# A change to a kernel

A Trainium2 kernel in raw Bass. Each change is traced through the code before it is run; then its result is given, and at the end why.

## The inputs

From the reference program:

~~~python
kernel_name = 'mk_adj_ffn_d2_adj_r2_4f2064'
~~~

The reference program's inputs, by name, type and shape:

~~~text
x: float32 [2048, 512]
adj: float32 [2048, 2048]
L0_gnn_W_seq: float32 [512, 512]
L0_gnn_a1: float32 [32]
L0_gnn_a2: float32 [32]
L0_gnn_W_out: float32 [512, 512]
L0_gnn_b_out: float32 [512]
L0_ffn_gate_w: float32 [512, 8]
L0_ffn_w_gate: float32 [8, 512, 384]
L0_ffn_w_up: float32 [8, 512, 384]
L0_ffn_w_down: float32 [8, 384, 512]
L1_ffn_Wr: float32 [512, 8]
L1_ffn_br: float32 [8]
L1_ffn_W1: float32 [8, 512, 2048]
L1_ffn_b1: float32 [8, 2048]
L1_ffn_W2: float32 [8, 2048, 512]
L1_ffn_b2: float32 [8, 512]
~~~

## The kernel

This version passes the check below. Parts that the changes do not touch are left out, as marked.

~~~python
from contextlib import ExitStack
import concourse.bass as bass
from concourse import mybir
F32 = mybir.dt.float32
F32R = mybir.dt.float32r
BF16 = mybir.dt.bfloat16
U32 = mybir.dt.uint32
I32 = mybir.dt.int32
ALU = mybir.AluOpType
ACT = mybir.ActivationFunctionType
AX = mybir.AxisListType
RMAX = bass.bass_isa.ReduceOp.max
P = 128
N = 2048
D = 512
NT = N // P
KD = D // P
H = 16
DH = D // H
E = 8
TOPK = 2
# ... lines 22 to 29 left out
EPS = 1e-5
# ... lines 31 to 35 left out
def rounds(eng, total, period, step, tail=2):
# ... lines 37 to 43 left out
class Chain:
    def __init__(self, eng, sem, passed=None):
        self.eng, self.sem, self.n, self.off, self.passed = eng, sem, 0, 0, passed
    def link(self, ins):
        self.n += 1
        ins.then_inc(self.sem, 1)
        self.hold()
    def hold(self):
        self.eng.wait_ge(self.sem, self.off + self.n)
        if self.passed is not None:
            self.eng.sem_inc(self.passed, 1)
    def loop(self, i, per_round):
        self.off = i * per_round
# ... lines 57 to 64 left out
    def sb(self, name, shape, dt=F32):
        return self.stack.enter_context(self.nc.sbuf_tensor(f"{self.tag}_{name}", shape, dt))
    def ps(self, name, shape, dt=F32):
        return self.stack.enter_context(self.nc.psum_tensor(f"{self.tag}_{name}", shape, dt))
    def sem(self, name):
        s = self.nc.alloc_semaphore(f"{self.tag}_{name}")
        SPENT.append(s)
        return s
def constants(nc, k):
    with ExitStack() as st:
        c = Ctx(nc, st, "const")
        filled, shaped = c.sem("filled"), c.sem("shaped")
        with nc.Block() as block:
            @block.gpsimd
            def _(pool):
# ... lines 80 to 89 left out
                pool.iota(k.expert_id[:], pattern=[[1, E]], base=0, channel_multiplier=0,
                          allow_small_or_imprecise_dtypes=True).then_inc(shaped, 1)
                pool.iota(k.block_start[:], pattern=[[BR, N // BR]], base=0, channel_multiplier=0,
                          allow_small_or_imprecise_dtypes=True).then_inc(shaped, 1)
                pool.iota(k.block_id[:], pattern=[[1, NB0]], base=0, channel_multiplier=0,
# ... lines 95 to 107 stand in the diff
            @block.vector
            def _(dve):
                ch = Chain(dve, ch_s)
                for n in range(NT):
                    dve.bn_aggr(mv[:, n, :], bn[:, n, :]).then_inc(ch_s, 1)
                ch.n = NT
                dve.wait_ge(ch_s, NT)
# ... lines 115 to 125 stand in the diff
                act.activation(root[:], var[:], ACT.Sqrt).then_inc(root_ready, 1)
def project_heads(nc, k, x_sb, mean, rstd, w_hi, w_lo, seq, s1, s2, adjT, adjT_dram, isolated, iso_row):
    with ExitStack() as st:
        c = Ctx(nc, st, "proj")
        FILL = 4
        xn = c.sb("xn", [P, 2, D])
# ... lines 132 to 145 left out
        with nc.Block() as block:
            @block.sync
            def _(sp):
                def spill(q):
                    sp.dma_start(adjT_dram[512 * q:512 * q + 512, :].rearrange("(t p) n -> p t n", p=P),
                                 adjT[:, 4 * q:4 * q + 4, :]).then_inc(spilled[q], 16)
                spill(3)
                sp.wait_ge(iso_kept, 1)
                sp.dma_start(iso_row.rearrange("a (t p) -> (a t) p", p=P), isoT[:]).then_inc(iso_wrote, 16)
                sp.wait_ge(iso_wrote, 16)
                sp.dma_start(iso[:], iso_row.to_broadcast([P, N])).then_inc(iso_in, 16)
                for q in range(3):
                    spill(q)
                for q in range(4):
                    sp.wait_ge(spilled[q], 16)
            @block.gpsimd
            def _(pool):
                pool.wait_ge(iso_cast, 1)
                for t in range(NT - FILL):
                    if t % 4 == 0:
                        pool.wait_ge(spilled[t // 4], 16)
                    pool.tensor_tensor(adjT[:, t, :], adjT[:, t, :], isob[:], ALU.add).then_inc(filled_p, 1)
            @block.scalar
            def _(act):
# ... lines 170 to 174 left out
                def step(t, u, at, left):
# ... lines 176 to 178 left out
                    act.copy(seq[:, t, :], out[u][:]).then_inc(copied, 1)
# ... lines 180 to 185 left out
            def _(dve):
# ... lines 187 to 189 left out
                def norm(t, u):
                    dve.tensor_scalar(xn[:, u, :], x_sb[:, t, :], mean[:, bass.ds(t, 1)], rstd[:, bass.ds(t, 1)],
                                      ALU.subtract, ALU.mult).then_inc(normed, 1)
# ... lines 193 to 195 left out
                def step(t, v, at, left):
# ... lines 197 to 205 left out
                    if v == 3:
# ... lines 207 to 209 left out
                        dve.tensor_tensor(a_t, a_t, isob[:], ALU.add).then_inc(filled_v, 1)
# ... lines 211 to 242 left out
def transpose_adj(nc, k, adj, adjT, isolated, rowsum, colsum, x, x_sb, bn, W_seq, a1, a2, w, w_hi, w_lo):
    with ExitStack() as st:
# ... lines 245 to 251 left out
        prod = c.sb("prod", [P, KD, H, DH])
        x_in = [c.sem(f"x_in{q}") for q in range(4)]
        cast, turned, kept, ended, stats = (c.sem(x) for x in ("cast", "turned", "kept", "ended", "stats"))
        w_in, halved, w_full, w_high, w_split = (c.sem(x) for x in ("w_in", "halved", "w_full", "w_high", "w_split"))
        passed = c.sem("passed")
        with nc.Block() as block:
            @block.sync
            def _(sp):
                for u in range(2):
                    sp.dma_start(a[:, u, :], adj[u * P:(u + 1) * P, :]).then_inc(loaded[u], 16)
                sp.dma_start(w[:, :, 0:D], W_seq.rearrange("(k p) n -> p k n", p=P)).then_inc(w_in, 16)
                sp.dma_start(a_rows[:, 0, :], a1.rearrange("(a d) -> a d", a=1).to_broadcast([P, DH])).then_inc(w_in, 16)
                sp.dma_start(a_rows[:, 1, :], a2.rearrange("(a d) -> a d", a=1).to_broadcast([P, DH])).then_inc(w_in, 16)
                with sp.Fori(1, NT // 2) as i:
                    for u in range(2):
                        sp.wait_ge(cast, 2 * i + u - 1)
                        sp.sem_inc(passed, 1)
                        sp.dma_start(a[:, u, :], adj[bass.ds((2 * i + u) * P, P), :]).then_inc(loaded[u], 16)
                for q in range(4):
                    sp.dma_start(x_sb[:, 4 * q:4 * q + 4, :],
                                 x[512 * q:512 * q + 512, :].rearrange("(t p) d -> p t d", p=P)).then_inc(x_in[q], 16)
            @block.gpsimd
            def _(pool):
                pool.wait_ge(w_in, 48)
                ch = Chain(pool, halved)
                for m in range(2):
                    for j in range(KD):
                        ch.link(pool.tensor_tensor(prod[:, j], w[:, j, 0:D].rearrange("p (h d) -> p h d", d=DH),
                                                   a_rows[:, m:m + 1, :].to_broadcast([P, H, DH]), ALU.mult))
                    width = DH // 2
                    while width > 1:
                        ch.link(pool.tensor_tensor(prod[:, :, :, 0:width], prod[:, :, :, 0:width],
                                                   prod[:, :, :, width:2 * width], ALU.add))
                        width //= 2
                    ch.link(pool.tensor_tensor(w[:, :, D + m * H:D + (m + 1) * H], prod[:, :, :, 0], prod[:, :, :, 1], ALU.add))
                pool.sem_inc(w_full, 1)
            @block.scalar
            def _(act):
                def cast_rows(t, u, fills):
                    act.wait_ge(loaded[u], 16 * fills)
                    act.wait_ge(turned, START + t - 1)
                    act.activation(ab[:, u, :], a[:, u, :], ACT.Copy, accum_out=rowsum[:, bass.ds(t, 1)]).then_inc(cast, 1)
                def step(t, u, at, left):
                    if left > 1:
                        cast_rows(t + 1, (u + 1) % 2, at(2) + (u + 1) // 2 + 1)
                act.wait_ge(loaded[0], 16)
                act.activation(ab[:, 0, :], a[:, 0, :], ACT.Copy, accum_out=rowsum[:, 0:1]).then_inc(cast, 1)
                rounds(act, NT, 2, step)
                act.wait_ge(w_full, 1)
                act.copy(w_hi[:], w[:]).then_inc(w_high, 1)
            @block.vector
            def _(dve):
                dve.sem_inc(kept, START)
                def step(t, u, at, left):
                    dve.wait_ge(turned, START + t + 1)
                    dve.tensor_copy(adjT[:, :, bass.ds(t * P, P)], turned_ps[u][:]).then_inc(kept, 1)
# ... lines 308 to 314 left out
                for n in range(NT):
                    if n % 4 == 0:
                        dve.wait_ge(x_in[n // 4], 16)
                    dve.bn_stats(bn[:, n, :], x_sb[:, n, :]).then_inc(stats, 1)
            @block.tensor
            def _(pe):
                pe.sem_inc(turned, START)
                def step(t, u, at, left):
                    pe.wait_ge(cast, t + 1)
                    pe.wait_ge(kept, START + t - 1)
                    for j in range(NT):
                        pe.transpose(turned_ps[u][:, j, :], ab[:, u, j * P:(j + 1) * P], k.identb[:])
                    for j in range(NT):
                        mm = pe.matmul(col_ps[:, j:j + 1], ab[:, u, j * P:(j + 1) * P], k.ones[:, 0:1], start=False,
                                       stop=False, skip_group_check=True)
                    mm.then_inc(turned, 1)
                pe.matmul(col_ps[:], k.zerob[:], k.zerob[:, 0:NT], start=True, stop=False, skip_group_check=True)
                rounds(pe, NT, 2, step)
def softmax_factors(nc, k, s1, s2, ea, eb, g, ns2, big_s2, s1_rows, rowsum, colsum, dinv):
    with ExitStack() as st:
# ... lines 335 to 340 left out
        deg, some, root, t = (c.sb(n, [P, NT]) for n in ("deg", "some", "root", "t"))
        s1T_ps = c.ps("s1T_ps", [H, NT, P])
        topped, maxed, difs, turned, kept, wrote = (c.sem(x) for x in ("topped", "maxed", "difs", "turned", "kept", "wrote"))
        ch_s, exps, deg_ready, rooted = c.sem("chain"), c.sem("exps"), c.sem("deg_ready"), c.sem("rooted")
        with nc.Block() as block:
            @block.vector
            def _(dve):
                dve.tensor_reduce(top[:], s2[:].rearrange("p t h -> p h t"), AX.X, ALU.max).then_inc(topped, 1)
                dve.tensor_scalar(ns2[:], s2[:], -1.0, None, ALU.mult).then_inc(ch_s, 1)
                dve.tensor_scalar(big_s2[:], s2[:], BIG, None, ALU.mult).then_inc(ch_s, 1)
# ... lines 351 to 353 left out
                ch = Chain(dve, ch_s)
                ch.n = 2
                dve.wait_ge(ch_s, 2)
                ch.link(dve.tensor_tensor(pos[:], s1[:], mrow, ALU.add))
                dve.tensor_scalar(pos[:], pos[:], 0.0, None, ALU.max).then_inc(difs, 1)
                dve.wait_ge(turned, 1)
                dve.tensor_copy(s1T[:], s1T_ps[:].rearrange("h t p -> h (t p)")).then_inc(kept, 1)
                ch.link(dve.tensor_tensor(deg[:], rowsum[:], colsum[:], ALU.add))
                ch.link(dve.tensor_scalar(deg[:], deg[:], 0.5, 1.0, ALU.mult, ALU.add))
# ... lines 363 to 373 stand in the diff
                pool.wait_ge(topped, 1)
                pool.partition_all_reduce(m[:], top[:], P, RMAX).then_inc(maxed, 1)
            @block.scalar
            def _(act):
                act.wait_ge(difs, 1)
                act.activation(ea[:], dif[:], ACT.Exp).then_inc(exps, 1)
                act.activation(eb[:], dif[:], ACT.Exp, scale=SLOPE).then_inc(exps, 1)
                act.wait_ge(difs, 2)
                act.activation(g[:], pos[:], ACT.Exp, scale=-(1.0 - SLOPE)).then_inc(exps, 1)
                act.wait_ge(deg_ready, 1)
                act.activation(root[:], deg[:], ACT.Sqrt).then_inc(rooted, 1)
            @block.tensor
            def _(pe):
                for n in range(NT):
                    mm = pe.transpose(s1T_ps[:, n, :], s1[:, n, :], k.ident[:])
                mm.then_inc(turned, 1)
            @block.sync
            def _(sp):
                sp.wait_ge(kept, 1)
                sp.dma_start(s1_rows, s1T[:]).then_inc(wrote, 16)
                sp.wait_ge(wrote, 16)
def attention(nc, k, adjT, seq, ea, eb, g, ns2, big_s2, s1_rows, tables):
    HB = NT // 2
    HW = N // 2
# ... lines 398 to 401 left out
    with ExitStack() as st:
# ... lines 403 to 421 left out
        def prepare(ch, h, b):
            v = vals[:].rearrange("p t (w c) -> p t w c", w=2)
            for w, e in ((0, ea), (1, eb)):
                f = e[:, :, bass.ds(h, 1)]
                ch.eng.tensor_tensor(v[:, :, w, 0:DH], seq[:, :, bass.ds(h * DH, DH)],
                                     f.to_broadcast([P, NT, DH]), ALU.mult).then_inc(ch.sem, 1)
                ch.eng.tensor_copy(v[:, :, w, DH:C1], f).then_inc(ch.sem, 1)
# ... lines 429 to 437 left out
        with nc.Block() as block:
            @block.sync
            def _(sp):
# ... lines 441 to 446 left out
                with sp.Fori(1, H // 2) as i:
                    for u in range(2):
# ... lines 449 to 452 left out
                        sp.dma_start(s1_row[:, u, :], s1_rows[bass.ds(2 * i + u, 1), :].to_broadcast([P, N])).then_inc(rows_in[u], 16)
                sp.wait_ge(cleared, 16 * len(tables))
            @block.scalar
            def _(act):
                with act.Fori(0, H // 2) as i:
                    for v in range(4):
                        u, half, n, h = v // 2, v % 2, 4 * i + v, 2 * i + v // 2
                        act.wait_ge(rows_in[u], 16 * (i + 1))
                        for j in range(NT):
                            if j not in STEPPED:
                                continue
                            src = s1_row[:, u, half * HW:(half + 1) * HW]
# ... lines 465 to 471 left out
            def _(pool):
                ch = Chain(pool, ch_p, passed_p)
                pool.wait_ge(parts_ready, 1)
                def head(h, u):
                    pool.wait_ge(mask_used, NT + 2 * NT * h)
                    pool.sem_inc(passed_p, 1)
                    prepare(ch, h + 1, 1 - u)
                    pool.sem_inc(parts_ready, 1)
                with pool.Fori(0, H // 2 - 1) as i:
                    ch.loop(i, 2 * LINKS)
                    head(2 * i, 0)
                    head(2 * i + 1, 1)
                assert ch.n == 2 * LINKS
                ch.off = (H // 2 - 2) * 2 * LINKS
                head(H - 2, 0)
            @block.vector
            def _(dve):
                ch = Chain(dve, ch_v)
                def masks(i, v, js):
# ... lines 491 to 493 left out
                    for j in js:
                        dve.wait_ge(mask_used, n * NT + j + 1)
                        at = adjT[:, j, half * HW:(half + 1) * HW]
                        if j not in STEPPED:
                            dve.scalar_tensor_tensor(out=mask[:, j, :], in0=s1_row[:, u, half * HW:(half + 1) * HW],
                                                     scalar=ns2[:, j, bass.ds(h, 1)], in1=at, op0=ALU.is_gt,
                                                     op1=ALU.mult).then_inc(masked, 1)
                        else:
                            q = STEPPED.index(j)
                            dve.wait_ge(stepped, n * len(STEPPED) + q + 1)
                            dve.tensor_tensor(mask[:, j, :], step[:, q % RD, :], at, ALU.mult).then_inc(masked, 1)
                def combine(i, v):
                    half, n, h = v % 2, 4 * i + v, 2 * i + v // 2
                    dve.wait_ge(mask_used, NT + (n + 1) * NT)
                    dve.tensor_reduce(sums[:], acc[v % 2][:, :, 0:6 * C1].rearrange("p b (s c) -> p b c s", s=3),
                                      AX.X, ALU.add).then_inc(acc_free, 1)
# ... lines 510 to 557 left out
    k.before = c.sb("before", [P, P], BF16)
# ... lines 559 to 565 left out
def project_out(nc, k, hid, x_dram, W_out, b_out, x_sb, bn):
    with ExitStack() as st:
# ... lines 568 to 581 left out
        passed, stats = c.sem("passed"), c.sem("stats")
        turned, high, low, summed = c.sem("turned"), c.sem("high"), c.sem("low"), c.sem("summed")
        staged, biased, negated, exped, added = c.sem("staged"), c.sem("biased"), c.sem("negated"), c.sem("exped"), c.sem("added")
        with nc.Block() as block:
            @block.sync
            def _(sp):
                sp.dma_start(w[:], W_out.rearrange("(k p) n -> p k n", p=P)).then_inc(loaded, 16)
                sp.dma_start(bias[:], b_out.rearrange("(a d) -> a d", a=1).to_broadcast([P, D])).then_inc(loaded, 16)
                for q in range(4):
                    sp.dma_start(x_sb[:, 4 * q:4 * q + 4, :],
                                 x_dram[512 * q:512 * q + 512, :].rearrange("(t p) d -> p t d", p=P)).then_inc(x_in, 16)
            @block.gpsimd
            def _(pool):
                def step(t, u, at, left):
                    pool.wait_ge(turned, START + t - 1)
                    pool.sem_inc(passed, 1)
                    pool.tensor_copy(tile[:, u, :], hid[:, t, :]).then_inc(staged, 1)
                for t in range(2):
                    pool.tensor_copy(tile[:, t, :], hid[:, t, :]).then_inc(staged, 1)
                with pool.Fori(1, NT // 2) as i:
                    for u in range(2):
                        step(2 * i + u, u, None, None)
# ... lines 604 to 675 left out
def route(nc, k, tag, x_sb, mean, rstd, W_r, b_r, xn, put_at, get_from, weight, block_expert, table=None, spill=None):
    capped = block_expert is None
    GROUPS = [slice(0, 2), slice(2, 4)] + [slice(n, n + 4) for n in range(4, NT, 4)]
    NG = len(GROUPS)
    G = max(g.stop - g.start for g in GROUPS)
    group_of = [g for g, tiles in enumerate(GROUPS) for _ in range(tiles.start, tiles.stop)]
    with ExitStack() as st:
# ... lines 683 to 712 left out
        loaded, stored, normed, turned, copied, scored, score_kept, backed = (
            c.sem(x) for x in ("loaded", "stored", "normed", "turned", "copied", "scored", "score_kept", "backed"))
        chosen_s, ranked, placed, put, gapped, exped, ch_s = (
# ... lines 716 to 718 left out
        with nc.Block() as block:
            @block.sync
            def _(sp):
                sp.dma_start(w[:], W_r.rearrange("(k p) e -> p k e", p=P)).then_inc(loaded, 16)
                if b_r is not None:
                    sp.dma_start(bias[:], b_r.rearrange("(a d) -> a d", a=1).to_broadcast([P, E])).then_inc(loaded, 16)
                if spill is not None:
                    for q in range(4):
                        sp.dma_start(spill[512 * q:512 * q + 512, :].rearrange("(t p) d -> p t d", p=P),
                                     x_sb[:, 4 * q:4 * q + 4, :]).then_inc(stored, 16)
                    sp.wait_ge(stored, 64)
            if capped:
                @block.gpsimd
                def _(pool):
                    for g in range(NG):
                        pool.wait_ge(placed, g + 1)
                        dispatch(pool, xn, put_at, table, put, members(g))
                    pool.wait_ge(put, SENT)
# ... lines 737 to 753 left out
            def _(pe):
# ... lines 755 to 769 left out
                def rank(g):
                    pe.wait_ge(chosen_s, g + 1)
                    tiles = GROUPS[g]
                    pe.matmul(rank_ps[:, tiles, :], k.before[:], sel[:, tiles, :], start=True, stop=True)
                    pe.matmul(total_ps[:, tiles, :], k.ones[:], sel[:, tiles, :], start=True, stop=True).then_inc(ranked, 1)
# ... lines 775 to 779 left out
                pe.wait_ge(loaded, 16 if b_r is None else 32)
# ... lines 781 to 785 left out
            def _(dve):
                for n in range(NT):
                    dve.tensor_scalar(xn[:, n, :], x_sb[:, n, :], mean[:, n:n + 1], rstd[:, n:n + 1],
                                      ALU.subtract, ALU.mult).then_inc(normed, 1)
# ... lines 790 to 797 left out
                def choose(g):
                    tiles = GROUPS[g]
# ... lines 800 to 804 left out
                    for n in members(g):
                        dve.max(best[:, n, :], logits[:, n, :]).then_inc(ch_s, 1)
                    ch.n += len(members(g))
                    ch.hold()
                    for n in members(g):
                        dve.max_index(best_id[:, n, :], best[:, n, :], logits[:, n, :]).then_inc(ch_s, 1)
# ... lines 811 to 813 left out
                    for q in range(TOPK):
                        dve.tensor_tensor(hot[q][:, tiles, :], spread(k.expert_id[:], len(members(g))),
                                          chosen[:, tiles, q:q + 1].to_broadcast([P, len(members(g)), E]), ALU.is_equal).then_inc(ch_s, 1)
                    ch.n += TOPK
                    ch.hold()
                    dve.tensor_tensor(sel[:, tiles, :], hot[0][:, tiles, :], hot[1][:, tiles, :], ALU.add).then_inc(chosen_s, 1)
                def rank(g):
                    tiles = GROUPS[g]
# ... lines 822 to 825 left out
                def pick(out, values, tiles):
                    for q in range(TOPK):
                        dve.tensor_tensor(t[q][:, tiles, :], hot[q][:, tiles, :], values[:, tiles, :], ALU.mult).then_inc(ch_s, 1)
                    ch.n += TOPK
                    ch.hold()
                    for q in range(TOPK):
                        dve.tensor_reduce(out[:, q, tiles], t[q][:, tiles, :], AX.X, ALU.add).then_inc(ch_s, 1)
                    ch.n += TOPK
                    ch.hold()
                def place(tiles):
# ... lines 836 to 841 left out
                    if not capped:
                        dve.tensor_copy(get_from[:, :, tiles], slot[:, :, tiles]).then_inc(placed, 1)
                        dve.tensor_copy(put_at[:, :, tiles], slot[:, :, tiles]).then_inc(placed, 1)
# ... lines 845 to 847 left out
                    ch.link(dve.tensor_tensor(far[:, :, tiles], far[:, :, tiles], slot[:, :, tiles], ALU.add))
                    dve.tensor_copy(put_at[:, :, tiles], far[:, :, tiles]).then_inc(placed, 1)
                    ch.link(dve.tensor_copy(get_from[:, :, tiles], slot[:, :, tiles]))
# ... lines 851 to 856 left out
                if not capped:
                    ch.link(dve.tensor_tensor(cmp[:], before_tile[:, NT:NT + 1, :].rearrange("p a e -> p e a").to_broadcast([P, E, N // BR]),
                                              k.block_start[:].rearrange("p (a t) -> p a t", a=1).to_broadcast([P, E, N // BR]), ALU.is_gt))
                    ch.link(dve.tensor_reduce(blocks[:], cmp[:], AX.X, ALU.add))
                    ch.link(dve.memset(ends[:, 0:1], 0.0))
                    for e in range(E):
                        ch.link(dve.tensor_tensor(ends[:, e + 1:e + 2], ends[:, e:e + 1], blocks[:, e:e + 1], ALU.add))
                    ch.link(dve.tensor_tensor(cmpb[:], spread(ends[:, 1:E + 1], NB0),
                                              k.block_id[:].rearrange("p (b a) -> p b a", a=1).to_broadcast([P, NB0, E]), ALU.is_le))
                    ch.link(dve.tensor_reduce(blk[:], cmpb[:], AX.X, ALU.add))
                    ch.link(dve.tensor_scalar(block_expert[:], blk[:], float(E - 1), None, ALU.min))
                    ch.link(dve.tensor_scalar(ends[:], ends[:], float(BR), None, ALU.mult))
                    place(slice(0, NT))
                dve.wait_ge(exped, 1)
                ch.link(dve.tensor_scalar(gap[:], tail[:], 1.0, None, ALU.add))
                ch.link(dve.reciprocal(weight[:, 0, :], gap[:]))
                ch.link(dve.tensor_tensor(weight[:, 1, :], weight[:, 0, :], tail[:], ALU.mult))
                if capped:
                    ch.link(dve.tensor_tensor(weight[:], weight[:], kept[:], ALU.mult))
def dispatch(pool, xn, put_at, table, put, tiles):
    for n in tiles:
        for q in range(TOPK):
# ... lines 879 to 920 stand in the diff
    with ExitStack() as st:
        c = Ctx(nc, st, "moe0")
        x, y = xn[:, 0:4, :], xn[:, 4:6, :]
        put = c.sem("put")
# ... lines 925 to 940 left out
        stored = [c.sem(f"stored{u}") for u in range(2)]
# ... lines 942 to 948 left out
        with nc.Block() as block:
            @block.sync
            def _(sp):
                sp.sem_inc(stored[0], 16)
                sp.sem_inc(stored[1], 16)
                def load_rows(p, r):
                    sp.dma_start(x[:, 2 * r:2 * r + 2, :], table[bass.ds(p * BR, BR), :].rearrange("(s q) d -> q s d", q=P)).then_inc(x_in[r], 16)
                def load_weights(p, r):
                    ex = sp.value_load(block_expert[0:1, bass.ds(p, 1)], min_val=0, max_val=E - 1)
                    for dst, src in zip(raws[r], (w_gate, w_up, w_down)):
                        sp.dma_start(dst[:], src[bass.ds(ex, 1), :, :].rearrange("a (k q) i -> q (a k) i", q=P)).then_inc(w_in[r], 16)
                def store(b, u):
                    sp.wait_ge(evac, b + 1)
                    sp.sem_inc(passed_s, 1)
                    sp.dma_start(returned[bass.ds(b * P, P), :], y[:, u, :]).then_inc(stored[u], 16)
# ... lines 964 to 984 left out
                for u in range(2):
                    sp.wait_ge(stored[u], 16 * (NB0 + 1))
            @block.gpsimd
            def _(pool):
                dispatch(pool, xn, put_at, table, put, range(NT))
                pool.wait_ge(put, SENT)
# ... lines 991 to 1054 left out
            def _(dve):
# ... lines 1056 to 1061 left out
                def gate_up(b, v):
                    dve.wait_ge(gated, b + 1)
                    dve.tensor_tensor(h[v % 2][:], sg[:, v % 2, :], u_ps[v % 2][:, 0:I0], ALU.mult).then_inc(hidden, 1)
# ... lines 1065 to 1070 left out
                def step(b, v, at, left):
# ... lines 1072 to 1077 left out
                    dve.wait_ge(stored[u], 16 * (at(2) + v // 2 + 1))
# ... lines 1079 to 1083 left out
                for n in range(3):
                    split_w(0, 0, n)
                split_x(0, 0)
                gate_up(0, 0)
                split_x(1, 1)
# ... lines 1089 to 1098 stand in the diff
        at = c.sb("at", [P, R, HW], BF16)
        s = [c.sb(f"s{r}", [P, HW], F32R) for r in range(R)]
        acc = [c.ps(f"acc{b}", [P, D]) for b in range(HB)]
# ... lines 1102 to 1113 stand in the diff
                for half in range(2):
                    for j in range(NT):
                        if half or j >= R:
# ... lines 1117 to 1132 stand in the diff
                    if j >= R:
                        dve.wait_ge(low, j - R + 1)
                        dve.wait_ge(kept, j - R + 1)
                    dve.tensor_scalar(z_tile(j), src[:, j, :], mean[:, j:j + 1], z_scale[:, j:j + 1],
                                      ALU.subtract, ALU.mult).then_inc(made, 1)
                def finish(half):
# ... lines 1139 to 1185 stand in the diff
            def _(pe):
                pe.sem_inc(used, R)
                pe.sem_inc(read, HB)
                with pe.Fori(0, 2) as half:
                    for j in range(NT):
                        pe.wait_ge(built, half * NT + j + 1)
                        pe.wait_ge(low, j + 1)
                        for b in range(HB):
# ... lines 1194 to 1196 left out
                            pe.matmul(acc[b][:], lhs, z_hi[:, j, :], start=(j == 0), stop=False)
                            mm = pe.matmul(acc[b][:], lhs, z_lo[:, j, :], start=False, stop=(j == NT - 1))
# ... lines 1199 to 1204 left out
def experts_mlp(nc, k, x_sb, table, W1, b1, W2, b2, returned, x_from):
    MC = D // P
    NC = HID // 512
    R = 4
    with ExitStack() as st:
# ... lines 1210 to 1230 left out
        up, act_done, h_high, h_low, down, y_done, stored = (
            c.sem(n) for n in ("up", "act_done", "h_high", "h_low", "down", "y_done", "stored"))
        passed_s, passed_p = c.sem("passed_sp"), c.sem("passed_pool")
        x_back = c.sem("x_back")
        with nc.Block() as block:
            @block.sync
            def _(sp):
                sp.sem_inc(stored, 16)
                sp.dma_start(b1_rows[:], b1.rearrange("e (m p) -> (e m) p", p=P)).then_inc(b1_in, 16)
                def chunk(e, n):
                    src = W1[bass.ds(e, 1), :, n * 512:(n + 1) * 512] if n < NC else \
                        W2[bass.ds(e, 1), (n - NC) * 512:(n - NC + 1) * 512, :]
                    sp.dma_start(raw[:, n % R], src.rearrange("a (k p) i -> p (a k) i", p=P)).then_inc(raw_in[n % R], 16)
                def store(e):
                    sp.wait_ge(y_done, START + CT * (e + 1))
                    sp.sem_inc(passed_s, 1)
                    sp.dma_start(returned[bass.ds(e * CAP, CAP), :].rearrange("(s p) d -> p s d", p=P), y[:]).then_inc(stored, 16)
                def rows(e):
                    sp.dma_start(x[:], table[bass.ds(e * CAP, CAP), :].rearrange("(s p) d -> p s d", p=P)).then_inc(x_in, 16)
# ... lines 1250 to 1272 left out
                sp.wait_ge(stored, 16 * (E + 1))
                sp.wait_ge(x_back, 64)
            @block.tensor
            def _(pe):
# ... lines 1277 to 1309 left out
                def expert(e, last):
# ... lines 1311 to 1313 left out
                    for n in range(NC):
                        down_chunk(e, n)
                        if n == 1 and not last:
# ... lines 1317 to 1322 left out
            def _(act):
# ... lines 1324 to 1332 left out
                def x_parts(e):
                    for j in range(KD):
                        act.wait_ge(turned, KD * e + j + 1)
                        act.copy(x_hi[:, j, :], xT_ps[j % 2][:]).then_inc(x_high, 1)
                def gelus(e, n):
                    for m in range(MC):
                        g = (HID // P) * e + n * MC + m
                        act.wait_ge(up, g + 1)
                        act.wait_ge(h_low, START + (HID // P) * e + max(n * MC + m - 1, 0))
                        act.activation(hf[:, m % 2, :], h_ps[m % 2][:], ACT.Gelu,
                                       bias=b1_col[:, bass.ds(e, 1), n * MC + m]).then_inc(act_done, 1)
# ... lines 1344 to 1351 stand in the diff
                        w_part(e, n + 2)
                    for n in range(NC):
                        if n == 1 and not last:
                            x_parts(e + 1)
                        if n < NC - 2:
                            w_part(e, NC + n + 2)
                        elif not last:
# ... lines 1359 to 1363 left out
            def _(dve):
# ... lines 1365 to 1369 left out
                def x_parts(e):
                    for j in range(KD):
                        dve.wait_ge(x_high, KD * e + j + 1)
                        dve.tensor_tensor(x_lo[:, j, :], xT_ps[j % 2][:], x_hi[:, j, :], ALU.subtract).then_inc(x_low, 1)
# ... lines 1374 to 1376 left out
                        dve.tensor_tensor(h_lo[n * MC + m][:], hf[:, m % 2, :], h_hi[n * MC + m][:], ALU.subtract).then_inc(h_low, 1)
                def finish(e):
                    dve.wait_ge(down, NC * (e + 1))
                    dve.wait_ge(b2_in, 16 * (e + 1))
                    dve.wait_ge(stored, 16 * e + 16)
# ... lines 1382 to 1389 stand in the diff
                        w_part(e, n + 2)
                    for n in range(NC):
                        if n == 1 and not last:
                            x_parts(e + 1)
                        if n < NC - 2:
                            w_part(e, NC + n + 2)
                        elif not last:
# ... lines 1397 to 1402 left out
            def _(pool):
                with pool.Fori(0, E) as e:
                    pool.wait_ge(y_done, START + CT * e + 0)
                    pool.sem_inc(passed_p, 1)
                    pool.dma_start(b2_row[:], b2[bass.ds(e, 1), :].to_broadcast([P, D])).then_inc(b2_in, 16)
def graph_moe_kernel(nc, x, adj, W_seq, a1, a2, W_out, b_out, gate_w, w_gate, w_up, w_down, Wr, br, W1, b1, W2, b2, out):
    rows0, rows1 = NB0 * BR, E * CAP
    def scratch(name, shape):
        return nc.dram_tensor(name, shape, F32, kind="Internal").ap()
    s1_rows, iso_row = scratch("s1_rows", [H, N]), scratch("iso_row", [1, N])
    sent0, back0 = scratch("sent0", [rows0, D]), scratch("back0", [rows0, D])
    sent1, back1 = scratch("sent1", [rows1, D]), scratch("back1", [rows1, D])
    x3 = scratch("x3", [N, D])
    SPENT.clear()
    adjT_dram = nc.dram_tensor("adjT_dram", [N, N], BF16, kind="Internal").ap()
    with ExitStack() as st:
        c = Ctx(nc, st, "all")
        k = make_constants(nc, c)
        mean, rstd, dinv = c.sb("mean", [P, NT]), c.sb("rstd", [P, NT]), c.sb("dinv", [P, NT])
        bn = c.sb("bn", [P, NT, 6])
        put_at, get_from = c.sb("put_at", [P, TOPK, NT], U32), c.sb("get_from", [P, TOPK, NT], U32)
        weight = c.sb("weight", [P, TOPK, NT])
        constants(nc, k)
        with ExitStack() as st1:
            c1 = Ctx(nc, st1, "one")
            seq = c1.sb("seq", [P, NT, D])
            with ExitStack() as st2:
# ... lines 1430 to 1433 left out
                with ExitStack() as st3:
                    c3 = Ctx(nc, st3, "first")
                    x_in, w = c3.sb("x", [P, NT, D]), c3.sb("w", [P, KD, WC])
                    w_hi, w_lo = c3.sb("w_hi", [P, KD, WC], F32R), c3.sb("w_lo", [P, KD, WC], F32R)
                    transpose_adj(nc, k, adj, adjT, isolated, rowsum, colsum, x, x_in, bn, W_seq, a1, a2, w, w_hi, w_lo)
                    norm_stats(nc, "norm0", bn, mean, rstd)
                    project_heads(nc, k, x_in, mean, rstd, w_hi, w_lo, seq, s1, s2, adjT, adjT_dram, isolated, iso_row)
                softmax_factors(nc, k, s1, s2, ea, eb, g, ns2, big_s2, s1_rows, rowsum, colsum, dinv)
                attention(nc, k, adjT, seq, ea, eb, g, ns2, big_s2, s1_rows, [sent0, sent1])
            recycle(nc)
            with ExitStack() as st2:
                c2 = Ctx(nc, st2, "two")
                x_sb, block_expert = c2.sb("x", [P, NT, D]), c2.sb("block_expert", [P, NB0], I32)
                project_out(nc, k, seq, x, W_out, b_out, x_sb, bn)
                norm_stats(nc, "norm1", bn, mean, rstd)
# ... lines 1449 to 1468 stand in the diff
_OUTS = [((2048, 512), 'float32')]
def kernel(**inputs):
    import numpy as _np
    import concourse.bacc as _bacc
# ... lines 1473 to 1485 left out
    got = tuple(r.results[0][f"out_{i}_dram"] for i in range(len(_OUTS)))
    return got[0]
~~~

## The check

Each version is built for the chip and then run in the instruction-level simulator with its race detector on. The run must end, and the outputs must be finite and agree with the reference within bounds. A version can fail by a data race, a semaphore race, a deadlock, NaN or inf, wrong values, a read of memory that it has not written, or a refusal by the build. The simulator fills memory that was never written with NaN and refuses most reads of bytes that still belong to an earlier tile.

## Change 1, to the kernel above

~~~diff
--- before.py
+++ after.py
@@ -95,13 +95,18 @@
                           allow_small_or_imprecise_dtypes=True).then_inc(shaped, 1)
                 pool.wait_ge(shaped, 5)
                 pool.tensor_copy(k.identb[:], k.ident[:]).then_inc(shaped, 1)
+def newton_rsqrt(ch, out, root, value, t):
+    ch.link(ch.eng.reciprocal(out, root))
+    ch.link(ch.eng.tensor_tensor(t, out, out, ALU.mult))
+    ch.link(ch.eng.tensor_tensor(t, t, value, ALU.mult))
+    ch.link(ch.eng.tensor_scalar(t, t, -0.5, 1.5, ALU.mult, ALU.add))
+    ch.link(ch.eng.tensor_tensor(out, out, t, ALU.mult))
 def norm_stats(nc, tag, bn, mean, rstd):
     with ExitStack() as st:
         c = Ctx(nc, st, tag)
         mv = c.sb("mv", [P, NT, 2])
         var = c.sb("var", [P, NT])
         root = c.sb("root", [P, NT])
-        r0 = c.sb("r0", [P, NT])
         t = c.sb("t", [P, NT])
         ch_s, var_ready, root_ready = c.sem("chain"), c.sem("var_ready"), c.sem("root_ready")
         with nc.Block() as block:
@@ -115,11 +120,7 @@
                 ch.link(dve.tensor_copy(mean[:], mv[:, :, 0]))
                 dve.tensor_scalar(var[:], mv[:, :, 1], EPS, None, ALU.add).then_inc(var_ready, 1)
                 dve.wait_ge(root_ready, 1)
-                ch.link(dve.reciprocal(r0[:], root[:]))
-                ch.link(dve.tensor_tensor(t[:], r0[:], r0[:], ALU.mult))
-                ch.link(dve.tensor_tensor(t[:], t[:], var[:], ALU.mult))
-                ch.link(dve.tensor_scalar(t[:], t[:], -0.5, 1.5, ALU.mult, ALU.add))
-                dve.tensor_tensor(rstd[:], r0[:], t[:], ALU.mult).then_inc(ch_s, 1)
+                newton_rsqrt(ch, rstd[:], root[:], var[:], t[:])
             @block.scalar
             def _(act):
                 act.wait_ge(var_ready, 1)
@@ -363,11 +364,7 @@
                 ch.link(dve.tensor_scalar(some[:], deg[:], 0.0, None, ALU.is_gt))
                 dve.tensor_scalar(deg[:], deg[:], 1e-30, None, ALU.max).then_inc(deg_ready, 1)
                 dve.wait_ge(rooted, 1)
-                ch.link(dve.reciprocal(dinv[:], root[:]))
-                ch.link(dve.tensor_tensor(t[:], dinv[:], dinv[:], ALU.mult))
-                ch.link(dve.tensor_tensor(t[:], t[:], deg[:], ALU.mult))
-                ch.link(dve.tensor_scalar(t[:], t[:], -0.5, 1.5, ALU.mult, ALU.add))
-                ch.link(dve.tensor_tensor(dinv[:], dinv[:], t[:], ALU.mult))
+                newton_rsqrt(ch, dinv[:], root[:], deg[:], t[:])
                 dve.tensor_tensor(dinv[:], dinv[:], some[:], ALU.mult).then_inc(ch_s, 1)
             @block.gpsimd
             def _(pool):
@@ -879,42 +876,45 @@
             pool.indirect_dma_start(out=table, out_offset=bass.IndirectOffsetOnAxis(ap=put_at[:, q, n:n + 1], axis=0),
                                     in_=xn[:, n, :], in_offset=None, bounds_check=table.shape[0] - 1,
                                     oob_is_err=False).then_inc(put, 16)
-def gather_experts(nc, tag, table, get_from, weight, x_sb, bn=None, out=None):
+def gather_rows(pool, table, get_from, y, got, added, tiles):
+    R = len(got)
+    for n in range(TOPK * tiles.start, TOPK * tiles.stop):
+        if n >= R:
+            pool.wait_ge(added, n - R + 1)
+        pool.indirect_dma_start(out=y[:, n % R, :], out_offset=None, in_=table,
+                                in_offset=bass.IndirectOffsetOnAxis(ap=get_from[:, n % TOPK, n // TOPK:n // TOPK + 1], axis=0)
+                                ).then_inc(got[n % R], 16)
+def add_rows(dve, tile, y, got, added, weight, x_sb):
+    R = len(got)
+    for q in range(TOPK):
+        n = TOPK * tile + q
+        dve.wait_ge(got[n % R], 16 * (n // R + 1))
+        if q:
+            dve.wait_ge(added, n)
+        dve.scalar_tensor_tensor(out=x_sb[:, tile, :], in0=y[:, n % R, :], scalar=weight[:, q, tile:tile + 1],
+                                 in1=x_sb[:, tile, :], op0=ALU.mult, op1=ALU.add).then_inc(added, 1)
+def combine_out(nc, tag, table, get_from, weight, x_sb, out):
     with ExitStack() as st:
         c = Ctx(nc, st, tag)
-        R = 8
+        R = 12
         y = c.sb("y", [P, R, D])
         got = [c.sem(f"got{r}") for r in range(R)]
-        added, stored, stats = (c.sem(n) for n in ("added", "stored", "stats"))
+        added, stored = c.sem("added"), c.sem("stored")
         with nc.Block() as block:
             @block.gpsimd
             def _(pool):
-                for n in range(NT * TOPK):
-                    if n >= R:
-                        pool.wait_ge(added, n - R + 1)
-                    pool.indirect_dma_start(out=y[:, n % R, :], out_offset=None, in_=table,
-                                            in_offset=bass.IndirectOffsetOnAxis(ap=get_from[:, n % TOPK, n // TOPK:n // TOPK + 1], axis=0)
-                                            ).then_inc(got[n % R], 16)
+                gather_rows(pool, table, get_from, y, got, added, range(NT))
             @block.vector
             def _(dve):
-                for n in range(NT * TOPK):
-                    tile, q = n // TOPK, n % TOPK
-                    dve.wait_ge(got[n % R], 16 * (n // R + 1))
-                    if n:
-                        dve.wait_ge(added, n)
-                    dve.scalar_tensor_tensor(out=x_sb[:, tile, :], in0=y[:, n % R, :], scalar=weight[:, q, tile:tile + 1],
-                                             in1=x_sb[:, tile, :], op0=ALU.mult, op1=ALU.add).then_inc(added, 1)
-                    if bn is not None and q == TOPK - 1:
-                        dve.wait_ge(added, n + 1)
-                        dve.bn_stats(bn[:, tile, :], x_sb[:, tile, :]).then_inc(stats, 1)
-            if out is not None:
-                @block.sync
-                def _(sp):
-                    for q in range(4):
-                        sp.wait_ge(added, 8 * q + 8)
-                        sp.dma_start(out[512 * q:512 * q + 512, :].rearrange("(t p) d -> p t d", p=P),
-                                     x_sb[:, 4 * q:4 * q + 4, :]).then_inc(stored, 16)
-                    sp.wait_ge(stored, 64)
+                for tile in range(NT):
+                    add_rows(dve, tile, y, got, added, weight, x_sb)
+            @block.sync
+            def _(sp):
+                for first, last in ((0, 4), (4, 8), (8, 12), (12, 14), (14, 15), (15, 16)):
+                    sp.wait_ge(added, TOPK * last)
+                    sp.dma_start(out[first * P:last * P, :].rearrange("(t p) d -> p t d", p=P),
+                                 x_sb[:, first:last, :]).then_inc(stored, 16)
+                sp.wait_ge(stored, 96)
 def experts_gated(nc, k, block_expert, xn, put_at, table, w_gate, w_up, w_down, returned):
     STEPS = NB0 * BR // P
     PERIOD = 4
@@ -1089,10 +1089,12 @@
                 split_h(0, 0)
                 split_next(0, lambda n: 0)
                 rounds(dve, STEPS, PERIOD, step, 3)
-def graph_product(nc, tag, adjT_dram, adj, src, norm, z_hi, z_lo, out, bn):
+def graph_product(nc, tag, adjT_dram, adj, src, gather, dinv, z_hi, z_lo, out, bn):
     HB = NT // 2
     HW = N // 2
     R = 4
+    G = 4
+    RY = 8
     with ExitStack() as st:
         c = Ctx(nc, st, tag)
         a = c.sb("a", [P, R, HW])
@@ -1102,12 +1104,17 @@
         loaded = [c.sem(f"loaded{r}") for r in range(R)]
         built, used, summed, read, stats = (c.sem(n) for n in ("built", "used", "summed", "read", "stats"))
         scales, made, high, low, kept = (c.sem(n) for n in ("scales", "made", "high", "low", "kept"))
-        if norm is not None:
-            mean, rstd, dinv = norm
+        if gather is not None:
+            table, get_from, weight = gather
+            y = c.sb("y", [P, RY, D])
             z = c.sb("z", [P, R, D])
-            half_dinv, z_scale = c.sb("half_dinv", [P, NT]), c.sb("z_scale", [P, NT])
+            half_dinv, z_scale, mean, var, root, rstd, t = (
+                c.sb(n, [P, NT]) for n in ("half_dinv", "z_scale", "mean", "var", "root", "rstd", "t"))
+            mv = c.sb("mv", [P, NT, 2])
+            got = [c.sem(f"got{r}") for r in range(RY)]
+            added, varied, rooted, ch_s = (c.sem(n) for n in ("added", "varied", "rooted", "chain"))
         def z_tile(j):
-            return z[:, j % R, :] if norm is not None else src[:, j, :]
+            return z[:, j % R, :] if gather is not None else src[:, j, :]
         with nc.Block() as block:
             @block.sync
             def _(sp):
@@ -1117,16 +1124,25 @@
                             sp.wait_ge(built, half * NT + j - R + 1)
                         cols = slice(half * HW, (half + 1) * HW)
                         sp.dma_start(at[:, j % R, :], adjT_dram[j * P:(j + 1) * P, cols]).then_inc(loaded[j % R], 16)
-                        if adj is not None:
+                        if gather is not None:
                             sp.dma_start(a[:, j % R, :], adj[j * P:(j + 1) * P, cols]).then_inc(loaded[j % R], 16)
             def build(eng, half, j):
                 eng.wait_ge(used, half * NT + j + 1)
-                per = 16 if adj is None else 32
+                per = 16 if gather is None else 32
                 eng.wait_ge(loaded[j % R], per * (half * (NT // R) + j // R + 1))
-                if adj is not None:
+                if gather is not None:
                     eng.tensor_tensor(s[j % R][:], a[:, j % R, :], at[:, j % R, :], ALU.add).then_inc(built, 1)
                 else:
                     eng.copy(s[j % R][:], at[:, j % R, :]).then_inc(built, 1)
+            if gather is not None:
+                @block.gpsimd
+                def _(pool):
+                    for g in range(NT // G):
+                        gather_rows(pool, table, get_from, y, got, added, range(g * G, g * G + G))
+                        for j in range(g * G, g * G + G):
+                            build(pool, 0, j)
+                    for j in range(NT):
+                        build(pool, 1, j)
             @block.vector
             def _(dve):
                 def make(j):
@@ -1139,47 +1155,62 @@
                     for b in range(HB):
                         o = out[:, half * HB + b, :]
                         dve.wait_ge(summed, half * HB + b + 1)
-                        if norm is not None:
+                        if gather is not None:
                             dve.scalar_tensor_tensor(out=o, in0=acc[b][:], scalar=half_dinv[:, half * HB + b:half * HB + b + 1],
                                                      in1=o, op0=ALU.mult, op1=ALU.add).then_inc(read, 1)
                         else:
                             dve.tensor_tensor(o, acc[b][:], o, ALU.add).then_inc(read, 1)
-                    if bn is not None:
+                    if gather is None:
                         dve.wait_ge(read, (half + 2) * HB)
                         for b in range(HB):
                             dve.bn_stats(bn[:, half * HB + b, :], out[:, half * HB + b, :]).then_inc(stats, 1)
-                if norm is not None:
-                    dve.tensor_scalar(half_dinv[:], dinv[:], 0.5, None, ALU.mult).then_inc(scales, 1)
-                    dve.tensor_tensor(z_scale[:], rstd[:], dinv[:], ALU.mult).then_inc(scales, 1)
-                    dve.wait_ge(scales, 2)
-                    make(0)
-                    make(1)
-                for j in range(NT):
-                    if adj is not None:
-                        build(dve, 0, j)
-                    if norm is not None and j + 2 < NT:
-                        make(j + 2)
+                def split(j):
                     dve.wait_ge(high, j + 1)
                     dve.tensor_tensor(z_lo[:, j, :], z_tile(j), z_hi[:, j, :], ALU.subtract).then_inc(low, 1)
-                if norm is not None:
+                if gather is None:
+                    for j in range(NT):
+                        split(j)
+                else:
+                    ch = Chain(dve, ch_s)
+                    ch.link(dve.tensor_scalar(half_dinv[:], dinv[:], 0.5, None, ALU.mult))
+                    for g in range(NT // G):
+                        tiles = slice(g * G, g * G + G)
+                        for n in range(g * G, g * G + G):
+                            add_rows(dve, n, y, got, added, weight, src)
+                            dve.wait_ge(added, TOPK * n + TOPK)
+                            ch.link(dve.bn_stats(bn[:, n, :], src[:, n, :]))
+                        for n in range(g * G, g * G + G):
+                            dve.bn_aggr(mv[:, n, :], bn[:, n, :]).then_inc(ch_s, 1)
+                        ch.n += G
+                        ch.hold()
+                        dve.tensor_scalar(var[:, tiles], mv[:, tiles, 1], EPS, None, ALU.add).then_inc(varied, 1)
+                        ch.link(dve.tensor_copy(mean[:, tiles], mv[:, tiles, 0]))
+                        dve.wait_ge(rooted, g + 1)
+                        newton_rsqrt(ch, rstd[:, tiles], root[:, tiles], var[:, tiles], t[:, tiles])
+                        ch.link(dve.tensor_tensor(z_scale[:, tiles], rstd[:, tiles], dinv[:, tiles], ALU.mult))
+                        for j in range(g * G, g * G + G):
+                            make(j)
+                        for j in range(g * G, g * G + G):
+                            split(j)
+                if gather is not None:
                     dve.wait_ge(kept, NT)
-                for j in range(R - 1) if adj is not None else ():
-                    build(dve, 1, j)
                 finish(0)
-                for j in range(R - 1, NT) if adj is not None else ():
-                    build(dve, 1, j)
                 finish(1)
             @block.scalar
             def _(act):
                 for j in range(NT):
-                    if norm is not None:
+                    if gather is not None:
+                        if j % G == 0:
+                            tiles = slice(j, j + G)
+                            act.wait_ge(varied, j // G + 1)
+                            act.activation(root[:, tiles], var[:, tiles], ACT.Sqrt).then_inc(rooted, 1)
                         act.wait_ge(made, j + 1)
                     act.copy(z_hi[:, j, :], z_tile(j)).then_inc(high, 1)
-                    if norm is not None:
+                    if gather is not None:
                         act.activation(out[:, j, :], z_tile(j), ACT.Copy, scale=dinv[:, j:j + 1]).then_inc(kept, 1)
-                    if adj is None:
+                    if gather is None:
                         build(act, 0, j)
-                if adj is None:
+                if gather is None:
                     for j in range(NT):
                         build(act, 1, j)
             @block.tensor
@@ -1344,8 +1375,8 @@
                         act.wait_ge(act_done, g + 3)
                         act.copy(h_hi[n * MC + m][:], hf[:, m % 2, :]).then_inc(h_high, 1)
                 w_part(0, 0)
+                x_parts(0)
                 w_part(0, 1)
-                x_parts(0)
                 def expert_(e, last):
                     for n in range(NC):
                         gelus(e, n)
@@ -1382,8 +1413,8 @@
                     for s in range(CT):
                         dve.tensor_tensor(y[:, s, :], y_ps[s][:], b2_row[:], ALU.add).then_inc(y_done, 1)
                 w_part(0, 0)
+                x_parts(0)
                 w_part(0, 1)
-                x_parts(0)
                 def expert_(e, last):
                     for n in range(NC):
                         h_parts(e, n)
@@ -1449,20 +1480,18 @@
                 xn = seq
                 route(nc, k, "route0", x_sb, mean, rstd, gate_w, None, xn, put_at, get_from, weight, block_expert)
                 experts_gated(nc, k, block_expert, xn, put_at, sent0, w_gate, w_up, w_down, back0)
-                gather_experts(nc, "get0", back0, get_from, weight, x_sb, bn=bn)
-                norm_stats(nc, "norm2", bn, mean, rstd)
                 recycle(nc)
                 with ExitStack() as st3:
                     c3 = Ctx(nc, st3, "diffuse")
                     z_hi, z_lo = c3.sb("z_hi", [P, NT, D], F32R), c3.sb("z_lo", [P, NT, D], F32R)
-                    graph_product(nc, "sym", adjT_dram, adj, x_sb, (mean, rstd, dinv), z_hi, z_lo, seq, None)
-                    graph_product(nc, "prod", adjT_dram, None, seq, None, z_hi, z_lo, x_sb, bn)
+                    graph_product(nc, "sym", adjT_dram, adj, x_sb, (back0, get_from, weight), dinv, z_hi, z_lo, seq, bn)
+                    graph_product(nc, "prod", adjT_dram, None, seq, None, None, z_hi, z_lo, x_sb, bn)
                 norm_stats(nc, "norm3", bn, mean, rstd)
                 route(nc, k, "route1", x_sb, mean, rstd, Wr, br, xn, put_at, get_from, weight, None, table=sent1,
                       spill=x3)
             recycle(nc)
             experts_mlp(nc, k, xn, sent1, W1, b1, W2, b2, back1, x3)
-            gather_experts(nc, "get1", back1, get_from, weight, xn, out=out)
+            combine_out(nc, "get1", back1, get_from, weight, xn, out)
 _INS = ['x', 'adj', 'L0_gnn_W_seq', 'L0_gnn_a1', 'L0_gnn_a2', 'L0_gnn_W_out', 'L0_gnn_b_out', 'L0_ffn_gate_w',
         'L0_ffn_w_gate', 'L0_ffn_w_up', 'L0_ffn_w_down', 'L1_ffn_Wr', 'L1_ffn_br', 'L1_ffn_W1', 'L1_ffn_b1',
         'L1_ffn_W2', 'L1_ffn_b2']
~~~

### Trace

1. The hunks in order.
   - `newton_rsqrt` is new. It is used in `norm_stats` (buffer `r0` dropped), in `softmax_factors`, and in `graph_product`.
   - `gather_experts` is split into `gather_rows` (Pool) and `add_rows` (DVE). `combine_out` uses them with R=12, `y` of 24 KiB, six stores and `stored` 96.
   - `graph_product`: `norm` becomes `gather`. New buffers are `y` (RY=8), `mean`, `var`, `root`, `rstd`, `t` and `mv`. New semaphores are `got`, `added`, `varied`, `rooted` and `chain`. The `s` builds move from DVE to Pool, and the DVE body runs in groups of four.
   - `experts_mlp`: `x_parts(0)` goes ahead of `w_part(0, 1)` on ACT and DVE.
   - Top level: `get0` and `norm2` are removed, and the sym call takes `back0`, `get_from` and `weight`.

2. `newton_rsqrt` in `norm_stats`. `rstd` holds the reciprocal and then the product in place. Does each read follow its write? Every op is a `ch.link`, which waits for its own count. After `ch.n = NT` and the mean link, the count is 17; the five links reach 22, one increment each. `var` was written by DVE without a chain link, but `root_ready` follows ACT's wait on `var_ready`, so its write has completed. In softmax the link sequence is unchanged; only `dinv` and `deg` are passed through names.

3. `combine_out`. For n=0..11 no wait applies. For n=12, slot 0, Pool waits `added` ≥ 1, so add 0 has read the slot. DVE then waits `got[0]` ≥ 32. The last is n=31: slot 7, Pool waits 20, DVE waits 16*(2+1)=48, and slot 7 has gathers 7, 19 and 31. Two gathers of a slot never overlap, because the later is issued after the earlier was consumed.

4. `add_rows` no longer waits when q=0. Could add 2 (tile 1) conflict with add 1 (tile 0)? They write different tiles of `x_sb`. Add 3 waits `added` ≥ 3, which covers add 2 on the same tile. All increments come from DVE.

5. Stores: waits are 8, 16, 24, 28, 30 and 32, for rows ending at 512, 1024, 1536, 1792, 1920 and 2048. The tiles agree, and 6*16=96. `xn` is loaded earlier by `experts_mlp`, whose SP waits `x_back` 64.

6. Sym, Pool against DVE, group 0. Gathers n=0..7 run without waits. Builds j=0..3 need `used` ≥ 1..4, met by `pe.sem_inc(used, R)`, and `loaded[j]` ≥ 32 from the two loads. DVE waits `got` at 16 and adds. Nothing in this group waits on a later Pool instruction.

7. Is there a cycle in group 1? Gather n=8 waits `added` ≥ 1 and n=15 waits 8, both from DVE group 0. Build j=4 waits `used` ≥ 5, so PE step 0 must finish, needing `built` ≥ 1 and `low` ≥ 1. `low` comes from `split(0)`, which needs `high` ≥ 1 from ACT. ACT needs `varied` ≥ 1 and `made` ≥ 1, all in DVE group 0. ACT then blocks at j=4 on `varied` ≥ 2, after serving tiles 0..3, so DVE can pass its splits. Group 3 is alike: gather 24 waits 17 and gather 31 waits 24.

8. Second half: `build(pool, 1, j)` waits `used` ≥ 17+j, meaning 13+j PE steps. Step 12+j used slot j%4, so the slot is free. SP loads half 1, j=0 after `built` ≥ 13, when build 12 has read slot 0. The `loaded` wait is 32*(4+0+1)=160, after five load pairs. DVE reaches `finish(0)` with no build in front and waits `summed`. The lines where PE waits on `read` are left out; they are not altered, and DVE no longer queues anything between the two finishes.

9. The statistics chain. `half_dinv` makes count 1; each group adds 4 `bn_stats` links, 4 `bn_aggr` with `ch.n += G` and `hold`, a mean link, 5 Newton links and `z_scale`. `bn_stats` on tile n follows `added` ≥ 2n+2. `var` reads `mv` after the hold. ACT reads `var` after `varied` ≥ g+1; DVE reads `root` after `rooted` ≥ g+1, which also orders `var`. `make` reads `mean` and `z_scale` after links. Every new name is written before its first read.

10. Removed `scales` wait: `half_dinv` is now linked, and `z_scale` as well. For j=4, `make` waits `low` ≥ 1 and `kept` ≥ 1; DVE issued the former in group 0 and ACT supplies the latter. Slot 0 of `z` is therefore free of both ACT reads and the split. `finish` reads `out` after `kept` ≥ 16.

11. Operand legality. Pool's add takes SBUF fp32 `a` and bf16 `at`, writing SBUF F32R `s`; no operand is in PSUM. Pool already adds bf16 tiles in `project_heads`. The Trainium skill does not say anything against mixed dtypes or float32r output there; its PSUM page bars GpSimd only from PSUM. Indirect gathers from Pool match the DMA page's assignment of indirect transfers to GPSIMD.

12. Space in sym, per partition: `x_sb`, `seq`, `z_hi`, `z_lo` 131072; `a` 16384; `at` 8192; `s` 16384; `y` 16384; `z` 8192. That is 196608. The SBUF page gives about 208 KiB usable, 212992, leaving 16384. Printed small tensors: 960 in the outer context and 576 in sym. Constants named on the page are mostly [128,128] tiles of 256 or 512 bytes, though some allocations are left out. A few KiB fits, with more than 5 KiB probably spare.

13. Prod branch: with `gather` None, `mean`, `y` and `z` are never touched; `split` runs for 16 tiles, ACT builds with `per` 16, and `bn_stats` runs after `read`. norm3 then recomputes the outer `mean` and `rstd`, so their stale norm1 values go unread in between.

14. `back0` before the gather: `experts_gated` ends with waits on `stored[u]` to 16*(NB0+1), so the rows have landed. `seq`, used there as `x` and `y`, is overwritten only later by ACT.

15. `experts_mlp`: does the swap starve PE? `x_parts(0)` needs `turned`, from transposes of `x`; PE's opening order is left out. ACT and DVE swap alike, so DVE's `x_high` wait meets ACT's copies in the same place. The order among `w_part` calls is kept. No printed line makes a transpose depend on weight chunk 1.

16. Forecast: no fault follows from the printed lines. The riskiest new access is Pool writing `s[j % R]` while PE may read it; `eng.wait_ge(used, half * NT + j + 1)` closes it. Residual doubts are the unseen PE prologue, Pool's float32r output and the unseen constants' space. A pass is expected.

Verdict before the run: it passes the check (chance of passing: 83 in 100).

### Result

The version passed the check.

## Why change 1 passed

A near version failed with a semaphore race:

~~~text
SemaphoreRace: DVE (I-6128) increments semaphore 104:sym_built from 16 to 17 and is not ordered after SP (I-5623)'s wait for it >= 14, which can be met by Pool (I-5830) (incremented it to 14) and also by this update: on hardware the wait may pass after either.
~~~

From that version to this one:

~~~diff
--- before.py
+++ after.py
@@ -1142,4 +1142,6 @@
                         for j in range(g * G, g * G + G):
                             build(pool, 0, j)
+                    for j in range(NT):
+                        build(pool, 1, j)
             @block.vector
             def _(dve):
@@ -1193,9 +1195,5 @@
                 if gather is not None:
                     dve.wait_ge(kept, NT)
-                for j in range(R - 1) if gather is not None else ():
-                    build(dve, 1, j)
                 finish(0)
-                for j in range(R - 1, NT) if gather is not None else ():
-                    build(dve, 1, j)
                 finish(1)
             @block.scalar
~~~

The place most likely to break was `built` in the `gather` branch. SP reloads a slot after `sp.wait_ge(built, half * NT + j - R + 1)`, a bare count that does not say which build finished. It is sound only if no later build's increment can arrive before the increments that the wait counts.

Here both `build(pool, 0, j)` and `build(pool, 1, j)` run on Pool, so one engine makes every increment. In the kernel before the change, DVE made them all.

The near version kept half 0 on Pool but ran `build(dve, 1, j)` for half 1. The message shows DVE raising `sym_built` from 16 to 17, unordered after SP's wait for >= 14. That wait is half 1, j=1: 16+1-4+1=14.

DVE's increment is likely that of `build(dve, 1, 0)`. That build needs `used` ≥ 17, hence 13 PE steps, and `loaded[0]` ≥ 160, which follows SP's wait for 13. Neither needs Pool's build 13. DVE could therefore supply the fourteenth count while build 13 still reads slot 1, which SP would then overwrite (not run).

The rule, from the message: a wait must not be reachable by an increment that it did not count, unless that increment is ordered after the wait or after the increments that the wait counted.

The trace in hindsight. The forecast was right, and the trace reached part of the cause. Step 8 decided it: it recounts the `used` wait 17+j, SP's wait at 13, the `loaded` wait of 160, and notes that no DVE build remains. It never says that Pool is now the sole incrementer of `built`, though step 4 makes that test for `added`. Step 16 names the `s[j % R]` reuse as the riskiest access instead.



Left-out lines bore on step 8 (PE's `read` waits), step 12 (constants) and step 15 (PE's opening). The pass settles these for the checker, with space and Pool's F32R output in step 11. It is no proof that the kernel runs right on the chip.

To carry over. When builds move from one engine to another, list every engine that increments each semaphore waited on by count, and check that no wait can be met by a second engine's increment that it did not count and that nothing orders after the wait or after the increments it counted.
